# Per-token scalar chain of the first layer norm moved from GpSimd to VectorE, split into scheduled pieces, with the powers left on GpSimd

A Trainium2 kernel in raw Bass, reviewed for correctness before it was run.

## The reference

~~~python
import numpy as np
import jax
import jax.numpy as jnp
def _softmax(x, axis=-1):
    return jax.nn.softmax(x, axis=axis)
def _gelu(x):
    return jax.nn.gelu(x, approximate=True)
def _silu(x):
    return jax.nn.silu(x)
def _sigmoid(x):
    return jax.nn.sigmoid(x)
def _layernorm(x, axis=-1, eps=1e-05):
    m = jnp.mean(x, axis=axis, keepdims=True)
    v = jnp.var(x, axis=axis, keepdims=True)
    return (x - m) / jnp.sqrt(v + eps)
def _scatter_add(tgt, idx, src, axis=0):
    return tgt.at[idx].add(src)
def _segment_sum(src, seg, n):
    return jax.ops.segment_sum(src, seg, n)
kernel_name = 'mk_vit_tower_postln_d1_tok_img256_r4_409163'
def setup_inputs(seed: int=0):
    np.random.seed(seed)
    _w = jnp.asarray
    def _rec_inputs():
        import jax
        import jax.numpy as jnp
        _rk = jax.random.key(seed)
        x = -7.10856e-05 + 0.999911 * jax.random.normal(jax.random.fold_in(_rk, 1), (8, 64, 128, 64), jnp.float32)
        return x
    x = _rec_inputs()
    def _L0_tok_setup():
        import jax, jax.numpy as jnp
        import numpy as np
        PATCH_LEN = 16
        STRIDE = 8
        PAD = 8
        key = jax.random.key(seed)
        k1, k2 = jax.random.split(key)
        x = jax.random.normal(k1, (32, 64, 128, 64), dtype=jnp.float32)
        in_feat = 64 * (PATCH_LEN // 2 + 1) * 2
        W = jax.random.normal(k2, (64, in_feat), dtype=jnp.float32) * 0.02
        return {'x': x, 'W': W}
    _L0_tok_all = _L0_tok_setup()
    _L0_tok_in = {k: v for k, v in _L0_tok_all.items() if k in ('W',)}
    del _L0_tok_all
    def _L0_attn_setup():
        import jax, jax.numpy as jnp
        import numpy as np
        TEMPERATURE = 1.0
        W_BLEND = 0.8
        EPS = 1e-12
        def _l2norm(x):
            n = jnp.sqrt(jnp.sum(x * x, axis=-1, keepdims=True))
            return x / jnp.maximum(n, EPS)
        key = jax.random.key(seed)
        feats = jax.random.normal(key, (4, 512, 64), dtype=jnp.float32)
        return {'feats': feats}
    _L0_attn_all = _L0_attn_setup()
    _L0_attn_in = {k: v for k, v in _L0_attn_all.items() if k in ()}
    del _L0_attn_all
    def _L0_ffn_setup():
        import jax, jax.numpy as jnp
        import numpy as np
        NUM_EXPERTS = 8
        TOP_K = 2
        B, S, D = (8, 2048, 64)
        def _moe(tokens, router_w, w1, b1, w2, b2):
            N = tokens.shape[0]
            E = router_w.shape[0]
            logits = tokens.astype(jnp.float32) @ router_w.astype(jnp.float32).T
            probs = jax.nn.softmax(logits, axis=-1)
            rw, re = jax.lax.top_k(probs, TOP_K)
            if TOP_K > 1:
                rw = rw / jnp.maximum(rw.sum(-1, keepdims=True), 1e-12)
            rw = rw.astype(tokens.dtype)
            combine = jnp.zeros((N, E), tokens.dtype).at[jnp.arange(N)[:, None], re].set(rw)
            out = tokens
            for e in range(E):
                h = jax.nn.gelu(tokens @ w1[e] + b1[e], approximate=False)
                y = h @ w2[e] + b2[e]
                out = out + combine[:, e:e + 1] * y
            return out
        key = jax.random.key(seed)
        ks = jax.random.split(key, 4)
        scale = 1.0 / np.sqrt(D).astype(np.float32)
        return {'input_embeddings': jax.random.normal(ks[0], (B, S, D), jnp.float32), 'router_w': jax.random.normal(ks[1], (NUM_EXPERTS, D), jnp.float32) * scale, 'w1': jax.random.normal(ks[2], (NUM_EXPERTS, D, D), jnp.float32) * scale, 'b1': jnp.zeros((NUM_EXPERTS, D), jnp.float32), 'w2': jax.random.normal(ks[3], (NUM_EXPERTS, D, D), jnp.float32) * scale, 'b2': jnp.zeros((NUM_EXPERTS, D), jnp.float32)}
    _L0_ffn_all = _L0_ffn_setup()
    _L0_ffn_in = {k: v for k, v in _L0_ffn_all.items() if k in ('router_w', 'w1', 'b1', 'w2', 'b2')}
    del _L0_ffn_all
    return {'x': x, 'L0_tok_W': _L0_tok_in['W'], 'L0_ffn_router_w': _L0_ffn_in['router_w'], 'L0_ffn_w1': _L0_ffn_in['w1'], 'L0_ffn_b1': _L0_ffn_in['b1'], 'L0_ffn_w2': _L0_ffn_in['w2'], 'L0_ffn_b2': _L0_ffn_in['b2']}
def reference(x, L0_tok_W, L0_ffn_router_w, L0_ffn_w1, L0_ffn_b1, L0_ffn_w2, L0_ffn_b2):
    import jax
    import jax.numpy as jnp
    def _L0_tok_ref(x, W):
        import jax, jax.numpy as jnp
        import numpy as np
        PATCH_LEN = 16
        STRIDE = 8
        PAD = 8
        B, C, T, V = x.shape
        xp = jnp.pad(x, ((0, 0), (0, 0), (0, PAD), (0, 0)), mode='edge')
        Tp = T + PAD
        N = (Tp - PATCH_LEN) // STRIDE + 1
        idx = jnp.arange(N)[:, None] * STRIDE + jnp.arange(PATCH_LEN)[None, :]
        patches = xp[:, :, idx, :]
        patches = jnp.transpose(patches, (0, 4, 2, 3, 1))
        xf = jnp.fft.rfft(patches, axis=-2, norm='ortho')
        F = xf.shape[-2]
        x_real = xf.real.reshape(B, V, N, F * C)
        x_imag = xf.imag.reshape(B, V, N, F * C)
        x_emb = jnp.concatenate([x_real, x_imag], axis=-1)
        x_emb = x_emb @ W.T
        return x_emb.reshape(B, V * N, -1)
    def _L0_attn_ref(feats):
        import jax, jax.numpy as jnp
        import numpy as np
        TEMPERATURE = 1.0
        W_BLEND = 0.8
        EPS = 1e-12
        def _l2norm(x):
            n = jnp.sqrt(jnp.sum(x * x, axis=-1, keepdims=True))
            return x / jnp.maximum(n, EPS)
        B, N, C = feats.shape
        f = _l2norm(feats.reshape(B * N, C))
        scores = jnp.matmul(f, f.T) / TEMPERATURE
        attn = jax.nn.softmax(scores, axis=-1)
        feats_att = jnp.matmul(attn, f)
        feats_fcm = f * W_BLEND + feats_att * (1.0 - W_BLEND)
        return _l2norm(feats_fcm.reshape(B, N, C))
    def _L0_ffn_ref(input_embeddings, router_w, w1, b1, w2, b2):
        import jax, jax.numpy as jnp
        import numpy as np
        NUM_EXPERTS = 8
        TOP_K = 2
        B, S, D = (8, 2048, 64)
        def _moe(tokens, router_w, w1, b1, w2, b2):
            N = tokens.shape[0]
            E = router_w.shape[0]
            logits = tokens.astype(jnp.float32) @ router_w.astype(jnp.float32).T
            probs = jax.nn.softmax(logits, axis=-1)
            rw, re = jax.lax.top_k(probs, TOP_K)
            if TOP_K > 1:
                rw = rw / jnp.maximum(rw.sum(-1, keepdims=True), 1e-12)
            rw = rw.astype(tokens.dtype)
            combine = jnp.zeros((N, E), tokens.dtype).at[jnp.arange(N)[:, None], re].set(rw)
            out = tokens
            for e in range(E):
                h = jax.nn.gelu(tokens @ w1[e] + b1[e], approximate=False)
                y = h @ w2[e] + b2[e]
                out = out + combine[:, e:e + 1] * y
            return out
        b, s, d = input_embeddings.shape
        tokens = input_embeddings.reshape(b * s, d)
        return _moe(tokens, router_w, w1, b1, w2, b2).reshape(b, s, d)
    h = _L0_tok_ref(x, L0_tok_W)
    h = _layernorm(h + _L0_attn_ref(h), axis=-1)
    h = _layernorm(h + _L0_ffn_ref(h, L0_ffn_router_w, L0_ffn_w1, L0_ffn_b1, L0_ffn_w2, L0_ffn_b2), axis=-1)
    return h
_drawn_inputs = setup_inputs
def setup_inputs(seed=0):
    import zlib
    import numpy as np
    out = dict(_drawn_inputs(seed))
    spreads = {'L0_ffn_b1': (0.0, 0.332), 'L0_ffn_b2': (0.0, 0.1)}
    factors = {}
    for name, (base, spread) in spreads.items():
        noise = np.random.default_rng([zlib.crc32(name.encode()), seed]).standard_normal(out[name].shape)
        drawn = base * np.exp(spread * noise) if base else spread * noise
        out[name] = jnp.asarray(drawn.astype(out[name].dtype))
    for name, factor in factors.items():
        out[name] = (out[name] * factor).astype(out[name].dtype)
    return out
~~~

## The kernel before

This version passed the check below.

Parts that the change does not touch are left out, as marked.

~~~python
import math
from contextlib import ExitStack
import numpy as np
import concourse.bass as bass
from concourse import mybir
F32 = mybir.dt.float32
F16 = mybir.dt.float16
BF16 = mybir.dt.bfloat16
ALU = mybir.AluOpType
ACT = mybir.ActivationFunctionType
AX = mybir.AxisListType
B, C, T, V = 8, 64, 128, 64
PATCH, STRIDE = 16, 8
NP = (T + STRIDE - PATCH) // STRIDE + 1
NM = T // STRIDE
NF = 2 * (PATCH // 2 + 1)
FH = NF // 2
D = 64
E = 8
HALF = STRIDE // 2
BP = B // 2
NT = BP * NP
NTOK = 128 * NT
QC = 1024
NQ = NTOK // QC
PAIRS = NT // 2
BATCHES = ((0, 2), (2, 5), (5, 8))
BATCH_AT = (9, 21)
EARLY = 2
LATE_SQUARES = {2: 6, 3: 7}
LATE_HIGHS = {4: 5, 8: 6, 12: 7}
LATE_NORMS = {1: 6, 4: 7}
NS = NQ * NT
NC = NQ * PAIRS
SLOT_BANK = (0, 2)
def slot_of(s):
    return s % 2
def sums_bank(q):
    return 4 + 2 * ((q + 1) % 2)
def sums_part_at(q):
    return 17 if q < NQ - 1 else 3
def batch_of(g):
    return [n for n, (a, b) in enumerate(BATCHES) if a <= g < b][0]
(SUM_HH, LEAST, INV_H, MINUS_MEAN, MEAN8, VAR_H, VAR_S, COV, SUM8, OF_H, OF_S, VAR_OUT, INV_OUT, KAPPA, SHARE, DEN,
 SUM_SS, SUM_HS, NORM, INV, ALPHA, ONE, TWO, VAR) = range(24)
ROWS = 24
NPAIR = E // 2
G = 8
NG = NT // G
TP = G // 2
HID = NPAIR * 128
BLK = TP * 128
PARTS = 3
MASKS = 2 * PARTS
XR = 3
XLEN = NM * HALF * V
CONSTS = 128 + HALF * NF + E + D + 1 + G
LATE_CONSTS = 128 + MASKS + 128
def constants():
    c = np.zeros((128, CONSTS + HID + LATE_CONSTS), np.float32)
    c[:, 0:128] = np.eye(128)
    for half in range(2):
        for s in range(HALF):
            for f in range(PATCH // 2 + 1):
                a = 2 * math.pi * f * (HALF * half + s) / PATCH
                c[64 * half:64 * half + 64, 128 + NF * s + f] = math.cos(a) / math.sqrt(PATCH)
                c[64 * half:64 * half + 64, 128 + NF * s + NF // 2 + f] = -math.sin(a) / math.sqrt(PATCH)
    at = 128 + HALF * NF
    c[:, at:at + E] = np.arange(E) - E
    at += E
    for row in range(128):
        c[row, at:at + D] = -1.0 / D
        c[row, at + row % 64] += 1.0
    c[:, at + D] = 1.0 / 8
    at += D + 1
    c[:, at:at + G] = -0.5
    for e in range(E):
        for part in range(2):
            for n in range(2):
                c[64 * n + part * E + e, CONSTS + 64 * e:CONSTS + 64 * e + 64] = 0.5
    at = CONSTS + HID
    for n in range(2):
        rows = slice(64 * n, 64 * n + 64)
        c[rows, at + 64 * n:at + 64 * n + 64] = np.eye(64) - 1.0 / D
        for part in range(PARTS):
            first = 64 * n + 2 * E * part
            c[first:first + 2 * E, at + 128 + PARTS * n + part] = 0.5
            for row in range(first, first + 2 * E):
                c[row % E, at + 128 + MASKS + row] = 1.0
    return c
def tower(nc, x, W, router_w, w1, b1, w2, b2, consts, out):
    ctx = ExitStack()
    with ctx:
        def sb(name, shape, dt):
            return ctx.enter_context(nc.sbuf_tensor(name, shape, dt))
        def sem(name):
            return ctx.enter_context(nc.semaphore(name))
# ... lines 98 to 128 left out
        wpad = sb("wpad", [128, 128], F32)
        stat = sb("stat", [128, ROWS, NT], F32)
        halves_of = sb("halves_of", [128, NT], F32)
        rowsum = sb("rowsum", [128, NQ * NT], F32)
        rtmp = sb("rtmp", [128, 12, G * E], F32)
# ... lines 134 to 151 left out
        ps = ctx.enter_context(nc.psum_tensor("ps", [128, 4096], F32))
        def bank(i, n=1):
            return ps[:, 512 * i:512 * (i + n)]
        def part_bank(x, b):
            return bank(sums_bank(x) + b) if x < NQ - 1 else bank(5 + b)
        b2_rows = bank(6)[:, 256:256 + D]
        s_cst, s_self, s_wg, s_xe, s_w, s_w1r = (sem(n) for n in ("s_cst", "s_self", "s_wg", "s_xe", "s_w", "s_w1r"))
# ... lines 159 to 166 left out
        s_sc, s_pr, s_lo, s_straight, s_ph, s_pv, s_oev = (sem(n) for n in ("s_sc", "s_pr", "s_lo", "s_straight", "s_ph", "s_pv", "s_oev"))
        (s_mean, s_hc, s_hcsq, s_vh, s_at, s_spc, s_spq, s_cr, s_vs, s_cov, s_den, s_n2, s_inv, s_var, s_istd, s_ab, s_scaled, s_of_s, s_ln,
         s_htr, s_htev, s_lg, s_gap, s_route, s_centred, s_tanh, s_comb, s_ctr, s_cev, s_up, s_gelu, s_ex, s_hw, s_dn, s_yev, s_y, s_z,
         s_osq, s_var2, s_istd2, s_fin, s_out) = (sem(n) for n in (
             "s_mean", "s_hc", "s_hcsq", "s_vh", "s_at", "s_spc", "s_spq", "s_cr", "s_vs", "s_cov", "s_den", "s_n2", "s_inv", "s_var",
             "s_istd", "s_ab", "s_scaled", "s_of_s", "s_ln", "s_htr", "s_htev", "s_lg", "s_gap", "s_route", "s_centred", "s_tanh",
             "s_comb", "s_ctr", "s_cev", "s_up", "s_gelu", "s_ex", "s_hw", "s_dn", "s_yev", "s_y", "s_z", "s_osq",
             "s_var2", "s_istd2", "s_fin", "s_out"))
        s_ch = [sem(f"s_ch{i}") for i in range(3)]
        block = ctx.enter_context(nc.Block())
        def chained(eng, s, base=0):
            n = [0]
            def then(ins):
                n[0] += 1
                ins.then_inc(s, 1)
                eng.wait_ge(s, base + n[0])
            return then
        x_h = x.rearrange("b c (m h s) v -> b h c m (s v)", m=NM, h=2)
        out_t = out.rearrange("(bp b2) (v n) o -> bp b2 v n o", b2=2, n=NP)
        @block.sync
        def _(sp):
            sp.dma_start(wraw, W.rearrange("o (g c) -> o g c", c=C)).then_inc(s_wg, 16)
            def swapped(i):
                sp.wait_ge(s_hilo[i % 2], 16 * (i // 2 + 1))
                at = slice(1024 * i, 1024 * i + 1024)
                for rows in (0, 64):
                    sp.dma_start(lohi[64 - rows:128 - rows, at], hilo[rows:rows + 64, at]).then_inc(s_lohi[i % 2], 16)
            def transposed(i):
                sp.wait_ge(s_fs, i + 1)
                if i >= 1:
                    swapped(i - 1)
                if i >= 2:
                    sp.wait_ge(s_lohi[i % 2], 32 * (i // 2))
                sp.dma_start_transpose(hilo[:, 1024 * i:1024 * i + 1024].rearrange("p (j t) -> p j t", t=128),
                                       fs[:, G * i:G * i + G, :].rearrange("p j o -> p (j o)")).then_inc(s_hilo[i % 2], 16)
            for b in range(B):
                if b >= XR:
                    sp.wait_ge(s_prod, b - XR + 1)
                sp.dma_start(xring[0:64, b % XR, :, :, :].rearrange("p m s v -> p m (s v)"),
                             x_h[b, 0]).then_inc(s_xb[b % XR], 16)
            for i in range(NG):
                transposed(i)
            swapped(NG - 1)
            for g in range(NG):
                sp.wait_ge(s_fin, g + 1)
                n0 = g * G % NP
                for b2 in range(2):
                    sp.dma_start(out_t[g * G // NP, b2, :, n0:n0 + G, :],
                                 h[64 * b2:64 * b2 + 64, g * G:(g + 1) * G, :]).then_inc(s_out, 16)
            sp.wait_ge(s_out, 16 * 2 * NG)
        @block.gpsimd
        def _(pool):
            pool.memset(routers[:, :], 0.0).then_inc(s_zero, 1)
            pool.memset(comb[:, :, :, :], 0.0).then_inc(s_zero, 1)
            pool.memset(halves_of[:, :], -0.5).then_inc(s_zero, 1)
            pool.wait_ge(s_zero, 3)
            for half in range(2):
                rows = slice(64 * half, 64 * half + 64)
                pool.dma_start(xedge[rows], x[:, :, T - 1, :].rearrange("b c v -> c b v")).then_inc(s_xe, 16)
                pool.dma_start(w1s[rows].rearrange("p (e k) -> p e k", e=E),
                               w1.rearrange("e d k -> d e k")).then_inc(s_w, 16)
                with nc.allow_non_contiguous_dma(reason="512 floats"):
                    pool.dma_start(routers[rows, E * half:E * half + E], router_w.rearrange("e d -> d e")).then_inc(s_w, 16)
                pool.dma_start(w2s[rows], w2[half:E:2].rearrange("i k o -> k i o")).then_inc(s_w1r, 16)
                with nc.allow_non_contiguous_dma(reason="512 floats"):
                    pool.dma_start(b1s[rows], b1[half:E:2].rearrange("i k -> k i")).then_inc(s_w1r, 16)
            pool.dma_start(b2raw[:, :], b2).then_inc(s_b2r, 16)
            pool.wait_ge(s_cst, 16)
            nc.gpsimd.tensor_copy(ident16[:, :], ident).then_inc(s_id16, 1)
            pool.wait_ge(s_self, 32)
            nc.gpsimd.tensor_copy(sel[:, :], sel_f).then_inc(s_id16, 1)
            gt, pool_ts = nc.gpsimd.tensor_tensor, nc.gpsimd.tensor_scalar
            def sl(n):
                return slice(n * G, n * G + G)
            def wide(v):
                return v.unsqueeze(2).to_broadcast([128, G, D])
            for i in range(NG):
                pool.wait_ge(s_ss, i + 1)
                gt(stat[:, INV_H, sl(i)], stat[:, LEAST, sl(i)], minus_half, ALU.pow).then_inc(s_rt, 1)
                pool.wait_ge(s_rt, i + 1)
                gt(f[:, sl(i), :], h[:, sl(i), :], wide(stat[:, INV_H, sl(i)]), ALU.mult).then_inc(s_f, 1)
                pool.wait_ge(s_fhi, i + 1)
                gt(fs[:, sl(i), D:2 * D], f[:, sl(i), :], fs[:, sl(i), 0:D], ALU.subtract).then_inc(s_fs, 1)
            then = chained(pool, s_ch[2])
            def scalars(n):
                a, b = BATCHES[n]
                t = slice(a * G, b * G)
                def row(i):
                    return stat[:, i, t]
                halves = halves_of[:, t]
                pool.wait_ge(s_cov, b)
                pool.wait_ge(s_vh, min(b, NG))
                gt(row(SUM_SS), row(SUM8), row(SUM8), ALU.mult)
                gt(row(SUM_HS), row(SUM8), row(MEAN8), ALU.mult)
                pool_ts(row(KAPPA), row(INV_H), 0.8, None, ALU.mult)
                then(gt(row(TWO), row(COV), row(COV), ALU.add))
                gt(row(SUM_SS), row(SUM_SS), row(VAR_S), ALU.add)
                gt(row(NORM), row(KAPPA), row(SUM_HH), ALU.mult)
                then(gt(row(SUM_HS), row(SUM_HS), row(COV), ALU.add))
                then(gt(row(SUM_HS), row(SUM_HS), row(SUM_HS), ALU.add))
                pool.wait_ge(s_den, n + 1)
                then(pool_ts(row(SHARE), row(DEN), 1.0 - 0.8, None, ALU.mult))
                gt(row(SUM_SS), row(SUM_SS), row(SHARE), ALU.mult)
                then(gt(row(SUM_HS), row(SUM_HS), row(SHARE), ALU.mult))
                then(gt(row(NORM), row(NORM), row(SUM_HS), ALU.add))
                gt(row(SUM_SS), row(SUM_SS), row(SHARE), ALU.mult)
                then(gt(row(NORM), row(NORM), row(KAPPA), ALU.mult))
                then(gt(row(NORM), row(NORM), row(SUM_SS), ALU.add))
                pool_ts(row(NORM), row(NORM), 1e-24, None, ALU.max).then_inc(s_n2, 1)
                pool.wait_ge(s_n2, n + 1)
                gt(row(INV), row(NORM), halves, ALU.pow).then_inc(s_inv, 1)
                pool.wait_ge(s_inv, n + 1)
                gt(row(ALPHA), row(KAPPA), row(INV), ALU.mult)
                then(gt(row(SHARE), row(SHARE), row(INV), ALU.mult))
                gt(row(ONE), row(VAR_S), row(SHARE), ALU.mult)
                gt(row(TWO), row(TWO), row(SHARE), ALU.mult)
                then(pool_ts(row(ALPHA), row(ALPHA), 1.0, None, ALU.add))
                gt(row(ONE), row(ONE), row(SHARE), ALU.mult)
                then(gt(row(VAR), row(ALPHA), row(VAR_H), ALU.mult))
                then(gt(row(VAR), row(VAR), row(TWO), ALU.add))
                then(gt(row(VAR), row(VAR), row(ALPHA), ALU.mult))
                then(gt(row(VAR), row(VAR), row(ONE), ALU.add))
                pool_ts(row(VAR), row(VAR), 1.0 / D, 1e-5, ALU.mult, ALU.add).then_inc(s_var, 1)
                pool.wait_ge(s_var, n + 1)
                gt(row(VAR), row(VAR), halves, ALU.pow).then_inc(s_istd, 1)
                pool.wait_ge(s_istd, n + 1)
                gt(row(OF_H), row(ALPHA), row(VAR), ALU.mult)
                gt(row(OF_S), row(SHARE), row(VAR), ALU.mult).then_inc(s_ab, 1)
            for n in range(len(BATCHES)):
                scalars(n)
            for z in range(NG):
                pool.wait_ge(s_var2, z + 1)
                gt(stat[:, INV_OUT, sl(z)], stat[:, VAR_OUT, sl(z)], minus_half, ALU.pow).then_inc(s_istd2, 1)
                pool.wait_ge(s_istd2, z + 1)
                gt(h[:, sl(z), :], h[:, sl(z), :], wide(stat[:, INV_OUT, sl(z)]), ALU.mult).then_inc(s_fin, 1)
        @block.tensor
        def _(pe):
            mm = nc.tensor.matmul
            pe.wait_ge(s_cst, 16)
            pe.wait_ge(s_wg, 16)
            for g in range(NF):
                for rows in (0, 64):
                    last = mm(ps[rows:rows + 64, 2048 + D * g:2048 + D * g + D], wraw[:, g, :], ident[0:D, 0:D],
                              start=True, stop=True)
            last.then_inc(s_wfold, 1)
            def product(b, q, s):
                return mm(bank(2 * (b % 2) + q).rearrange("p (m v) -> p m v", v=V), weff[:, s, :],
                          xring[:, b % XR, 8 * q:8 * q + 8, s, :], start=(s == 0), stop=(s == HALF - 1))
            def loaded(b):
                pe.wait_ge(s_xb[b % XR], 16 * (b // XR + 1))
                pe.wait_ge(s_xc[b % XR], 16 * (b // XR + 1))
            def first_products():
                for s in range(HALF):
                    pe.wait_ge(s_weff, s + 1)
                    for b in range(2):
                        if s == 0:
                            loaded(b)
                        for q in range(2):
                            last = product(b, q, s)
                        if s == HALF - 1:
                            last.then_inc(s_prod, 1)
            def products(b):
                loaded(b)
                pe.wait_ge(s_prodev, b - 1)
                for q in range(2):
                    for s in range(HALF):
                        last = product(b, q, s)
                last.then_inc(s_prod, 1)
            def tokens(i):
                bp, n0 = i // 2, 8 * (i % 2)
                pe.wait_ge(s_prodev, 2 * bp + 2)
                pe.wait_ge(s_padev, 1)
                pe.wait_ge(s_b2, 1)
                if i >= 2:
                    pe.wait_ge(s_h, i - 1)
                for k in range(8):
                    for s in range(2):
                        last = mm(bank(4 + i % 2 * 2 + s)[:, 64 * k:64 * k + 64],
                                  prod[64 * s:64 * s + 64, bp, n0 + k + s, :, :].rearrange("p c v -> p (c v)"),
# ... lines 346 to 445 left out
            def up(u):
# ... lines 447 to 449 left out
                for r in range(2):
                    rows = slice(64 * r, 64 * r + 64)
                    last = mm(bank(r), w1s[rows, 128 * i:128 * i + 128], hT[rows, BLK * y:BLK * y + BLK],
                              start=True, stop=True)
# ... lines 454 to 494 left out
            def expand(u):
# ... lines 496 to 499 left out
                for r in range(2):
                    rows = slice(64 * r, 64 * r + 2 * E)
                    last = mm(bank(2 + r), sel[rows, 128 * i:128 * i + 128], combT[rows, y % 2, :], start=True, stop=True)
                last.then_inc(s_ex, 1)
# ... lines 504 to 550 left out
        def _(act):
# ... lines 552 to 587 left out
            def sl(n):
                return slice(n * G, n * G + G)
            def centred_squared(i):
                act.wait_ge(s_hc, i + 1)
                if i >= 1:
                    act.wait_ge(s_vh, i)
                a(sq_h, h[:, sl(i), :], ACT.Square).then_inc(s_hcsq, 1)
            def part(x, b):
                return part_bank(x, b)[:, 0:4 * (D + 1)].rearrange("p (k o) -> p k o", o=D + 1)[:, :, 0:D]
            def sums_copied(x, b):
                act.wait_ge(s_at, 2 * x + b + 1)
# ... lines 599 to 601 left out
            def sums_squared(x, b):
                if x == 0 and b == 0:
                    act.wait_ge(s_ss, NG)
                if x >= 1:
                    act.wait_ge(s_vs, x)
                act.wait_ge(s_spc, 2 * x + b + 1)
                t = slice(G * x + 4 * b, G * x + 4 * b + 4)
                a(sq_s[:, 4 * b:4 * b + 4, :], f[:, t, :], ACT.Square).then_inc(s_spq, 1)
            def sums_scaled(y, j0, j1):
                if j0 == 0:
                    act.wait_ge(s_ab, batch_of(y) + 1)
                    act.wait_ge(s_spc, 2 * y + 2)
                    act.wait_ge(s_cov, y + 1)
                for j in range(G * y + j0, G * y + j1):
                    last = a(f[:, j, :], f[:, j, :], ACT.Copy, scale=stat[:, OF_S, j:j + 1])
                if j1 == G:
                    last.then_inc(s_of_s, 1)
# ... lines 619 to 699 left out
        def _(dve):
            tt, ts, cp, red = nc.vector.tensor_tensor, nc.vector.tensor_scalar, nc.vector.tensor_copy, nc.vector.tensor_reduce
            stt = nc.vector.scalar_tensor_tensor
            def wide(v, n, d=D):
                return v.unsqueeze(2).to_broadcast([128, n, d])
            dve.wait_ge(s_wfold, 1)
            raw = ps[:, 2048:2048 + NF * D].rearrange("p (r f o) -> p r f o", r=2, o=D)
# ... lines 707 to 709 left out
            for s in range(HALF):
                taps = dft[:, s, :].rearrange("p (r f) -> p r f", r=2).unsqueeze(3).to_broadcast([128, 2, FH, D])
                w, v = wdft[s % 2], wsum[s % 2]
                folded(tt(w, raw, taps, ALU.mult), 5 * s + 1)
                folded(tt(v[:, 0:FH], w[:, 0], w[:, 1], ALU.add), 5 * s + 2)
                folded(tt(v[:, FH:FH + 4], v[:, 0:4], v[:, 4:8], ALU.add), 5 * s + 3)
                folded(tt(v[:, 0:2], v[:, FH:FH + 2], v[:, FH + 2:FH + 4], ALU.add), 5 * s + 4)
                folded(tt(v[:, 2], v[:, 0], v[:, 8], ALU.add), 5 * s + 5)
                tt(weff[:, s, 0:D], v[:, 2], v[:, 1], ALU.add)
                tt(weff[:, s, D:2 * D], v[:, 2], v[:, 1], ALU.subtract).then_inc(s_weff, 1)
            dve.wait_ge(s_weff, HALF)
            red(wpad[:, :], weff[:, :, :].rearrange("p s k -> p k s"), AX.X, ALU.add).then_inc(s_wpad, 1)
            then = chained(dve, s_ch[0])
            dve.wait_ge(s_self, 32)
            dve.wait_ge(s_b2c, 1)
            then(cp(b2f[:, 0, :], b2_rows))
            for part in range(PARTS):
                then(cp(b2p[:, part, :], b2f[:, part, :]))
                if part + 1 < PARTS:
                    then(tt(b2f[:, part + 1, :], b2f[:, part, :], b2p[:, part, :], ALU.subtract))
            for n in range(2):
                at = PARTS * n
                then(ts(b2f[:, 3, :], b2p[:, 0, :], part_mask[:, at:at + 1], None, ALU.mult))
                then(stt(b2f[:, 3, :], b2p[:, 1, :], part_mask[:, at + 1:at + 2], b2f[:, 3, :], ALU.mult, ALU.add))
                then(stt(b2s[:, n, :], b2p[:, 2, :], part_mask[:, at + 2:at + 3], b2f[:, 3, :], ALU.mult, ALU.add))
            nc.vector.engine_nop().then_inc(s_b2, 1)
            def tokens_out(i):
# ... lines 737 to 739 left out
            def norms(i):
                sl = slice(G * i, G * i + G)
                dve.wait_ge(s_sqf, i + 1)
                then(red(stat[:, SUM_HH, sl], squares[:, i % 2], AX.X, ALU.add))
                ts(stat[:, LEAST, sl], stat[:, SUM_HH, sl], 1e-24, None, ALU.max).then_inc(s_ss, 1)
            for b in range(2, B):
                tokens_out(b - 2)
                norms(b - 2)
            tokens_out(B - 2)
            tokens_out(B - 1)
            def low_part(s):
                dve.wait_ge(s_pr, s + 1)
                if s >= 8:
                    dve.wait_ge(s_pv, s // 4 - 1)
                tt(probs_lo[:, s % 8, :], probs[:, s % 8, :], probs[:, s % 8, :].bitcast(BF16)[:, 1:2 * QC:2],
                   ALU.subtract).then_inc(s_lo, 1)
            def sums_out(q):
                dve.wait_ge(s_pv, (q + 1) * PAIRS // 2)
                cp(outT[:, q * QC:q * QC + QC], bank(sums_bank(q), 2)).then_inc(s_oev, 1)
            then = chained(dve, s_ch[1])
            def sl(n):
                return slice(n * G, n * G + G)
            def mean(i):
                if i == 0:
                    dve.wait_ge(s_f, NG)
                then(red(stat[:, SUM8, sl(i)], h[:, sl(i), :], AX.X, ALU.add))
                ts(stat[:, MEAN8, sl(i)], stat[:, SUM8, sl(i)], 8.0 / D, None, ALU.mult)
                ts(stat[:, MINUS_MEAN, sl(i)], stat[:, SUM8, sl(i)], -1.0 / D, None, ALU.mult).then_inc(s_mean, 1)
            def centred(i):
                dve.wait_ge(s_mean, i + 1)
                tt(h[:, sl(i), :], h[:, sl(i), :], wide(stat[:, MINUS_MEAN, sl(i)], G), ALU.add).then_inc(s_hc, 1)
            def token_variance(i):
                dve.wait_ge(s_hcsq, i + 1)
                red(stat[:, VAR_H, sl(i)], sq_h, AX.X, ALU.add).then_inc(s_vh, 1)
            def sums_crossed(x, b):
                t = slice(G * x + 4 * b, G * x + 4 * b + 4)
                dve.wait_ge(s_spc, 2 * x + b + 1)
                dve.wait_ge(s_hc, x + 1)
                if x >= 1:
                    dve.wait_ge(s_cov, x)
                part = part_bank(x, b)[:, 0:4 * (D + 1)].rearrange("p (k o) -> p k o", o=D + 1)
                cp(stat[:, SUM8, t].unsqueeze(2), part[:, :, D:D + 1])
                tt(by_s[:, 4 * b:4 * b + 4, :], h[:, t, :], f[:, t, :], ALU.mult).then_inc(s_cr, 1)
            def sums_variance(x):
                dve.wait_ge(s_spq, 2 * x + 2)
                red(stat[:, VAR_S, sl(x)], sq_s, AX.X, ALU.add).then_inc(s_vs, 1)
            def covariance(x):
                dve.wait_ge(s_cr, 2 * x + 2)
                red(stat[:, COV, sl(x)], by_s, AX.X, ALU.add).then_inc(s_cov, 1)
            def denominators(n):
                t = slice(BATCHES[n][0] * G, BATCHES[n][1] * G)
                then(red(stat[:, DEN, t], rowsum[:, :].rearrange("p (q k) -> p k q", q=NQ)[:, t, :], AX.X, ALU.add))
                nc.vector.reciprocal(stat[:, DEN, t], stat[:, DEN, t]).then_inc(s_den, 1)
            def scaled(y):
                dve.wait_ge(s_ab, batch_of(y) + 1)
                tt(h[:, sl(y), :], h[:, sl(y), :], wide(stat[:, OF_H, sl(y)], G), ALU.mult).then_inc(s_scaled, 1)
            def normed(y):
                dve.wait_ge(s_scaled, y + 1)
                dve.wait_ge(s_of_s, y + 1)
                tt(h[:, sl(y), :], h[:, sl(y), :], f[:, sl(y), :], ALU.add).then_inc(s_ln, 1)
            def final_variance(z):
                dve.wait_ge(s_osq, z + 1)
                then(red(stat[:, VAR_OUT, sl(z)], sq_o, AX.X, ALU.add))
                ts(stat[:, VAR_OUT, sl(z)], stat[:, VAR_OUT, sl(z)], 1.0 / D, 1e-5, ALU.mult, ALU.add).then_inc(s_var2, 1)
            def by_tile(v):
                return v.rearrange("p (t e) -> p t e", e=E)
            def R(i):
                return by_tile(rtmp[:, i, :])
            def of_tile(i):
                return wide(rsmall[:, i, :], G, E)
            numbers = enum.unsqueeze(1).to_broadcast([128, G, E])
            STEPS = 13
            NEEDS = {1: 0, 2: 1, 3: 2, 4: 3, 5: 4, 6: 5, 7: 6, 8: 7, 9: 7, 10: 8, 11: 10, 12: 11, 13: 12}
            def logits_out(y):
                dve.wait_ge(s_lg, y + 1)
                logits = by_tile(bank(7)[:, 0:G * E])
                then(red(rsmall[:, 0, :], logits, AX.X, ALU.max))
                tt(R(0), logits, of_tile(0), ALU.subtract).then_inc(s_centred, 1)
            def route(y, step):
                copies = combine[:, y % 2, :, 0:2 * E * PARTS].rearrange("p j (c e) -> p j c e", e=2 * E)
                high, low = copies[:, :, :, 0:E], copies[:, :, :, E:2 * E]
                if step in NEEDS:
                    dve.wait_ge(s_route, STEPS * y + NEEDS[step] + 1)
                else:
                    dve.wait_ge(s_centred, y + 1)
                if step == 0:
                    stt(R(2), R(0), 0.0, numbers, ALU.is_equal, ALU.mult).then_inc(s_route, 1)
                if step == 1:
                    red(rsmall[:, 1, :], R(2), AX.X, ALU.min).then_inc(s_route, 1)
                if step == 2:
                    tt(R(3), numbers, of_tile(1), ALU.is_equal).then_inc(s_route, 1)
                if step == 3:
                    stt(R(4), R(3), -1e30, R(0), ALU.mult, ALU.add).then_inc(s_route, 1)
                if step == 4:
                    red(rsmall[:, 2, :], R(4), AX.X, ALU.max).then_inc(s_gap, 1)
                    dve.wait_ge(s_gap, y + 1)
                    tt(R(5), R(4), of_tile(2), ALU.is_equal).then_inc(s_route, 1)
                if step == 5:
                    tt(R(6), R(5), numbers, ALU.mult).then_inc(s_route, 1)
                if step == 6:
                    red(rsmall[:, 4, :], R(6), AX.X, ALU.min).then_inc(s_route, 1)
                if step == 7:
                    tt(R(7), numbers, of_tile(4), ALU.is_equal).then_inc(s_route, 1)
                if step == 8:
                    tt(R(8), R(7), R(3), ALU.subtract).then_inc(s_route, 1)
                if step == 9:
                    tt(R(9), R(7), R(3), ALU.add).then_inc(s_route, 1)
                if step == 10:
                    dve.wait_ge(s_tanh, y + 1)
                    tt(R(10), R(8), of_tile(3), ALU.mult).then_inc(s_route, 1)
                if step == 11:
                    tt(R(11), R(10), R(9), ALU.add).then_inc(s_route, 1)
                if step == 12:
                    if y >= 2:
                        dve.wait_ge(s_ctr, y - 1)
                    cp(high, R(11).unsqueeze(2).to_broadcast([128, G, PARTS, E])).then_inc(s_route, 1)
                if step == 13:
                    tt(low, R(11).unsqueeze(2).to_broadcast([128, G, PARTS, E]), high, ALU.subtract).then_inc(s_comb, 1)
            def weigh(u, r):
                dve.wait_ge(s_gelu, 2 * u + r + 1)
                dve.wait_ge(s_ex, u + 1)
                if u >= 2:
                    dve.wait_ge(s_dn, u - 1)
                i = (2 * u + r) % 4
                tt(hidc[:, i, :], hid[:, i, :], bank(2 + r), ALU.mult).then_inc(s_hw, 1)
            def result_added(z):
                dve.wait_ge(s_y, z + 1)
                stt(h[:, sl(z), :], h[:, sl(z), :], 2.0, bank(5).rearrange("p (j o) -> p j o", o=D),
                    ALU.mult, ALU.add).then_inc(s_z, 1)
            STEPS_OF = {2: ((), (0,)), 3: ((1,), (2, 3)), 4: ((4,), (5,)), 5: ((6,), (7, 8)), 6: ((9, 10), (11,)), 7: ((12,), (13,))}
            def beside(q, t):
                if q <= NG // 2:
                    i = 2 * q - 2 + t // 10
                    if t in (3, 10):
                        mean(i)
                    if t in (5, 12):
                        centred(i)
                    if t in (8, 15):
                        token_variance(i)
                at = t - sums_part_at(q)
                if at in (1, 4):
                    sums_crossed(q - 1, at // 4)
                if at == 7:
                    sums_variance(q - 1)
                if at == 8:
                    covariance(q - 1)
                if q == NQ - 1:
                    if t in BATCH_AT:
                        denominators(BATCH_AT.index(t))
                    if t == 16:
                        scaled(0)
                    if t == 20:
                        normed(0)
                    if t == 23:
                        scaled(1)
                        logits_out(0)
                    if t == 24:
                        route(0, 0)
                        route(0, 1)
                    if t == 25:
                        route(0, 2)
                        route(0, 3)
                    if t == 26:
                        route(0, 4)
                        normed(1)
                    if t == 27:
                        route(0, 5)
                        route(0, 6)
                    if t == 28:
                        route(0, 7)
                        route(0, 8)
                    if t == 29:
                        route(0, 9)
                        route(0, 10)
                    if t == 30:
                        route(0, 11)
                        route(0, 12)
                    if t == 31:
                        route(0, 13)
            for s in range(NS):
                q, k = s // NT, s % NT
                if s in LATE_NORMS:
                    norms(LATE_NORMS[s])
                if q > 0 and k == 4:
                    sums_out(q - 1)
                low_part(s)
                if q >= 1 and k % 2:
                    beside(q, k // 2)
            sums_out(NQ - 1)
            for g in range(NG + 1):
                for s in range(8):
                    u, y, q, z = 4 * g + s // 2, g + 2, g + 1, g - 1
                    steps = STEPS_OF.get(s, ((), ())) if q < NG else ((), ())
                    if s % 2 == 1 and u < 4 * NG:
                        weigh(u, 0)
                    if s % 2 == 0 and 1 <= u <= 4 * NG:
                        weigh(u - 1, 1)
                    if g == 0 and s in (1, 3):
                        sums_crossed(NQ - 1, s // 2)
                    if g == 0 and s == 4:
                        sums_variance(NQ - 1)
                        covariance(NQ - 1)
                        denominators(2)
                    if s == 2 and q < NG:
                        logits_out(q)
                    for step in steps[0]:
                        route(q, step)
                    if s == 1 and y < NG:
                        scaled(y)
                    if s == 4 and z >= 0:
                        result_added(z)
                    for step in steps[1]:
                        route(q, step)
                    if s == 6 and z >= 0:
                        final_variance(z)
                    if s == 6 and y < NG:
                        normed(y)
_INS = ["x", "L0_tok_W", "L0_ffn_router_w", "L0_ffn_w1", "L0_ffn_b1", "L0_ffn_w2", "L0_ffn_b2"]
def kernel(**inputs):
    import numpy as _np
    import concourse.bacc as _bacc
    from concourse import mybir as _mybir
    from concourse.bass_utils import run_bass_kernel_spmd as _run
    nc = _bacc.Bacc("TRN2", target_bir_lowering=False, num_devices=1)
    arrays, args = {}, []
    for name in _INS:
        a = _np.ascontiguousarray(inputs[name])
        arrays[f"in_{name}_dram"] = a
        args.append(nc.dram_tensor(f"in_{name}_dram", a.shape, _mybir.dt.from_np(a.dtype), kind="ExternalInput").ap())
    c = constants()
    arrays["consts_dram"] = c
    args.append(nc.dram_tensor("consts_dram", c.shape, _mybir.dt.from_np(c.dtype), kind="ExternalInput").ap())
    args.append(nc.dram_tensor("out_dram", (B, V * NP, D), _mybir.dt.float32, kind="ExternalOutput").ap())
    tower(nc, *args)
    r = _run(nc, [arrays], core_ids=[0])
    return r.results[0]["out_dram"]
~~~

## The change

The long chain of small row operations that turns the token and attention sums into `OF_H` and `OF_S` ran on GpSimd, which is slow for elementwise work. The change moves that arithmetic to VectorE as `scalars(n, piece)`, six short pieces per batch threaded between the steps of `beside` and of the expert loop, so that the score pipeline keeps flowing. GpSimd keeps only the two `ALU.pow` calls in `powers(n)`, handing over through `s_n2`/`s_inv` and `s_var`/`s_istd`. A new row `ISTD` holds the second power, so that `VAR` is not overwritten in place.

~~~diff
--- before.py
+++ after.py
@@ -41,10 +41,10 @@
     return 17 if q < NQ - 1 else 3
 def batch_of(g):
     return [n for n, (a, b) in enumerate(BATCHES) if a <= g < b][0]
 (SUM_HH, LEAST, INV_H, MINUS_MEAN, MEAN8, VAR_H, VAR_S, COV, SUM8, OF_H, OF_S, VAR_OUT, INV_OUT, KAPPA, SHARE, DEN,
- SUM_SS, SUM_HS, NORM, INV, ALPHA, ONE, TWO, VAR) = range(24)
-ROWS = 24
+ SUM_SS, SUM_HS, NORM, INV, ALPHA, ONE, TWO, VAR, ISTD) = range(25)
+ROWS = 25
 NPAIR = E // 2
 G = 8
 NG = NT // G
 TP = G // 2
@@ -234,9 +234,9 @@
             pool.wait_ge(s_cst, 16)
             nc.gpsimd.tensor_copy(ident16[:, :], ident).then_inc(s_id16, 1)
             pool.wait_ge(s_self, 32)
             nc.gpsimd.tensor_copy(sel[:, :], sel_f).then_inc(s_id16, 1)
-            gt, pool_ts = nc.gpsimd.tensor_tensor, nc.gpsimd.tensor_scalar
+            gt = nc.gpsimd.tensor_tensor
             def sl(n):
                 return slice(n * G, n * G + G)
             def wide(v):
                 return v.unsqueeze(2).to_broadcast([128, G, D])
@@ -246,55 +246,17 @@
                 pool.wait_ge(s_rt, i + 1)
                 gt(f[:, sl(i), :], h[:, sl(i), :], wide(stat[:, INV_H, sl(i)]), ALU.mult).then_inc(s_f, 1)
                 pool.wait_ge(s_fhi, i + 1)
                 gt(fs[:, sl(i), D:2 * D], f[:, sl(i), :], fs[:, sl(i), 0:D], ALU.subtract).then_inc(s_fs, 1)
-            then = chained(pool, s_ch[2])
-            def scalars(n):
+            def powers(n):
                 a, b = BATCHES[n]
                 t = slice(a * G, b * G)
-                def row(i):
-                    return stat[:, i, t]
-                halves = halves_of[:, t]
-                pool.wait_ge(s_cov, b)
-                pool.wait_ge(s_vh, min(b, NG))
-                gt(row(SUM_SS), row(SUM8), row(SUM8), ALU.mult)
-                gt(row(SUM_HS), row(SUM8), row(MEAN8), ALU.mult)
-                pool_ts(row(KAPPA), row(INV_H), 0.8, None, ALU.mult)
-                then(gt(row(TWO), row(COV), row(COV), ALU.add))
-                gt(row(SUM_SS), row(SUM_SS), row(VAR_S), ALU.add)
-                gt(row(NORM), row(KAPPA), row(SUM_HH), ALU.mult)
-                then(gt(row(SUM_HS), row(SUM_HS), row(COV), ALU.add))
-                then(gt(row(SUM_HS), row(SUM_HS), row(SUM_HS), ALU.add))
-                pool.wait_ge(s_den, n + 1)
-                then(pool_ts(row(SHARE), row(DEN), 1.0 - 0.8, None, ALU.mult))
-                gt(row(SUM_SS), row(SUM_SS), row(SHARE), ALU.mult)
-                then(gt(row(SUM_HS), row(SUM_HS), row(SHARE), ALU.mult))
-                then(gt(row(NORM), row(NORM), row(SUM_HS), ALU.add))
-                gt(row(SUM_SS), row(SUM_SS), row(SHARE), ALU.mult)
-                then(gt(row(NORM), row(NORM), row(KAPPA), ALU.mult))
-                then(gt(row(NORM), row(NORM), row(SUM_SS), ALU.add))
-                pool_ts(row(NORM), row(NORM), 1e-24, None, ALU.max).then_inc(s_n2, 1)
                 pool.wait_ge(s_n2, n + 1)
-                gt(row(INV), row(NORM), halves, ALU.pow).then_inc(s_inv, 1)
-                pool.wait_ge(s_inv, n + 1)
-                gt(row(ALPHA), row(KAPPA), row(INV), ALU.mult)
-                then(gt(row(SHARE), row(SHARE), row(INV), ALU.mult))
-                gt(row(ONE), row(VAR_S), row(SHARE), ALU.mult)
-                gt(row(TWO), row(TWO), row(SHARE), ALU.mult)
-                then(pool_ts(row(ALPHA), row(ALPHA), 1.0, None, ALU.add))
-                gt(row(ONE), row(ONE), row(SHARE), ALU.mult)
-                then(gt(row(VAR), row(ALPHA), row(VAR_H), ALU.mult))
-                then(gt(row(VAR), row(VAR), row(TWO), ALU.add))
-                then(gt(row(VAR), row(VAR), row(ALPHA), ALU.mult))
-                then(gt(row(VAR), row(VAR), row(ONE), ALU.add))
-                pool_ts(row(VAR), row(VAR), 1.0 / D, 1e-5, ALU.mult, ALU.add).then_inc(s_var, 1)
+                gt(stat[:, INV, t], stat[:, NORM, t], halves_of[:, t], ALU.pow).then_inc(s_inv, 1)
                 pool.wait_ge(s_var, n + 1)
-                gt(row(VAR), row(VAR), halves, ALU.pow).then_inc(s_istd, 1)
-                pool.wait_ge(s_istd, n + 1)
-                gt(row(OF_H), row(ALPHA), row(VAR), ALU.mult)
-                gt(row(OF_S), row(SHARE), row(VAR), ALU.mult).then_inc(s_ab, 1)
+                gt(stat[:, ISTD, t], stat[:, VAR, t], halves_of[:, t], ALU.pow).then_inc(s_istd, 1)
             for n in range(len(BATCHES)):
-                scalars(n)
+                powers(n)
             for z in range(NG):
                 pool.wait_ge(s_var2, z + 1)
                 gt(stat[:, INV_OUT, sl(z)], stat[:, VAR_OUT, sl(z)], minus_half, ALU.pow).then_inc(s_istd2, 1)
                 pool.wait_ge(s_istd2, z + 1)
@@ -789,8 +751,51 @@
             def denominators(n):
                 t = slice(BATCHES[n][0] * G, BATCHES[n][1] * G)
                 then(red(stat[:, DEN, t], rowsum[:, :].rearrange("p (q k) -> p k q", q=NQ)[:, t, :], AX.X, ALU.add))
                 nc.vector.reciprocal(stat[:, DEN, t], stat[:, DEN, t]).then_inc(s_den, 1)
+            def scalars(n, piece):
+                a, b = BATCHES[n]
+                t = slice(a * G, b * G)
+                def row(i):
+                    return stat[:, i, t]
+                if piece == 0:
+                    dve.wait_ge(s_cov, b)
+                    dve.wait_ge(s_vs, b)
+                    dve.wait_ge(s_den, n + 1)
+                    ts(row(SHARE), row(DEN), 1.0 - 0.8, None, ALU.mult)
+                    ts(row(KAPPA), row(INV_H), 0.8, None, ALU.mult)
+                    tt(row(SUM_SS), row(SUM8), row(SUM8), ALU.mult)
+                    then(tt(row(SUM_HS), row(SUM8), row(MEAN8), ALU.mult))
+                if piece == 1:
+                    tt(row(SUM_SS), row(SUM_SS), row(VAR_S), ALU.add)
+                    tt(row(SUM_HS), row(SUM_HS), row(COV), ALU.add)
+                    then(tt(row(NORM), row(KAPPA), row(SUM_HH), ALU.mult))
+                    tt(row(SUM_SS), row(SUM_SS), row(SHARE), ALU.mult)
+                    then(stt(row(SUM_HS), row(SUM_HS), 2.0, row(SHARE), ALU.mult, ALU.mult))
+                if piece == 2:
+                    then(tt(row(NORM), row(NORM), row(SUM_HS), ALU.add))
+                    tt(row(SUM_SS), row(SUM_SS), row(SHARE), ALU.mult)
+                    then(tt(row(NORM), row(NORM), row(KAPPA), ALU.mult))
+                    then(tt(row(NORM), row(NORM), row(SUM_SS), ALU.add))
+                    ts(row(NORM), row(NORM), 1e-24, None, ALU.max).then_inc(s_n2, 1)
+                if piece == 3:
+                    dve.wait_ge(s_inv, n + 1)
+                    tt(row(ALPHA), row(KAPPA), row(INV), ALU.mult)
+                    then(tt(row(SHARE), row(SHARE), row(INV), ALU.mult))
+                    tt(row(ONE), row(VAR_S), row(SHARE), ALU.mult)
+                    stt(row(TWO), row(COV), 2.0, row(SHARE), ALU.mult, ALU.mult)
+                    then(ts(row(ALPHA), row(ALPHA), 1.0, None, ALU.add))
+                if piece == 4:
+                    tt(row(ONE), row(ONE), row(SHARE), ALU.mult)
+                    then(tt(row(VAR), row(ALPHA), row(VAR_H), ALU.mult))
+                    then(tt(row(VAR), row(VAR), row(TWO), ALU.add))
+                    then(tt(row(VAR), row(VAR), row(ALPHA), ALU.mult))
+                    then(tt(row(VAR), row(VAR), row(ONE), ALU.add))
+                    ts(row(VAR), row(VAR), 1.0 / D, 1e-5, ALU.mult, ALU.add).then_inc(s_var, 1)
+                if piece == 5:
+                    dve.wait_ge(s_istd, n + 1)
+                    tt(row(OF_H), row(ALPHA), row(ISTD), ALU.mult)
+                    tt(row(OF_S), row(SHARE), row(ISTD), ALU.mult).then_inc(s_ab, 1)
             def scaled(y):
                 dve.wait_ge(s_ab, batch_of(y) + 1)
                 tt(h[:, sl(y), :], h[:, sl(y), :], wide(stat[:, OF_H, sl(y)], G), ALU.mult).then_inc(s_scaled, 1)
             def normed(y):
@@ -866,8 +871,9 @@
                 dve.wait_ge(s_y, z + 1)
                 stt(h[:, sl(z), :], h[:, sl(z), :], 2.0, bank(5).rearrange("p (j o) -> p j o", o=D),
                     ALU.mult, ALU.add).then_inc(s_z, 1)
             STEPS_OF = {2: ((), (0,)), 3: ((1,), (2, 3)), 4: ((4,), (5,)), 5: ((6,), (7, 8)), 6: ((9, 10), (11,)), 7: ((12,), (13,))}
+            PIECE_AT = (1, 2, 3, 5, 6, 8)
             def beside(q, t):
                 if q <= NG // 2:
                     i = 2 * q - 2 + t // 10
                     if t in (3, 10):
@@ -883,10 +889,13 @@
                     sums_variance(q - 1)
                 if at == 8:
                     covariance(q - 1)
                 if q == NQ - 1:
-                    if t in BATCH_AT:
-                        denominators(BATCH_AT.index(t))
+                    for n, first in enumerate(BATCH_AT):
+                        if t == first:
+                            denominators(n)
+                        if t - first in PIECE_AT:
+                            scalars(n, PIECE_AT.index(t - first))
                     if t == 16:
                         scaled(0)
                     if t == 20:
                         normed(0)
@@ -953,8 +962,12 @@
                     if s == 6 and z >= 0:
                         final_variance(z)
                     if s == 6 and y < NG:
                         normed(y)
+                    if g == 0 and 4 <= s < 7:
+                        scalars(2, s - 4)
+                    if g == 1 and s in (1, 2, 5):
+                        scalars(2, {1: 3, 2: 4, 5: 5}[s])
 _INS = ["x", "L0_tok_W", "L0_ffn_router_w", "L0_ffn_w1", "L0_ffn_b1", "L0_ffn_w2", "L0_ffn_b2"]
 def kernel(**inputs):
     import numpy as _np
     import concourse.bacc as _bacc
~~~

## The check

The check is the build for the chip, then a run in the instruction-level simulator with its race detector on. The run must end, and the outputs must be finite and agree with the reference within bounds. The ways it can end:

A. it passes
B. a data race: two accesses to the same memory (SBUF, PSUM or DRAM) that nothing orders, a PSUM bank conflict among them
C. a semaphore race: a wait that different increments can meet, or an increment or clear that is not ordered with a wait and can change what the wait sees
D. deadlock or hang: instructions wait on each other for ever, whether the build finds the cycle, the simulator stops, or the run times out
E. NaN or inf turns up in an output or on the way
F. wrong values: finite, but they differ from the reference by more than the check allows
G. a read of memory that was never written or still holds another tile's data, or an access out of bounds
H. the build refuses the kernel: no space, an operand or instruction that the hardware rules do not allow, or a check of the builder such as low-precision accumulation
I. the chip stops the program with an error

## The review, before the run

**Who raises `s_ab` (highest risk).** Before the change GpSimd raised `s_ab`, so VectorE could wait on it anywhere behind its own increments of `s_cov`, `s_vh` and `s_den` that GpSimd's `scalars(n)` waited for. Now VectorE raises it itself, in piece 5: `tt(row(OF_S), row(SHARE), row(ISTD), ALU.mult).then_inc(s_ab, 1)`. Every VectorE wait on `s_ab` must therefore come later in VectorE's own program than the piece that raises it.

NT = 64, NQ = 8 and NG = 8. `beside(q, k // 2)` runs for odd k, so t goes 0..31 in order. At q = 7, `BATCH_AT = (9, 21)` and `PIECE_AT = (1, 2, 3, 5, 6, 8)`.

- Batch 0: `denominators(0)` at t = 9, then pieces 0 to 5 at t = 10, 11, 12, 14, 15, 17.
- Batch 1: `denominators(1)` at t = 21, then pieces at t = 22, 23, 24, 26, 27, 29.
- The unchanged line `if t == 16: scaled(0)` begins with `dve.wait_ge(s_ab, batch_of(y) + 1)`, that is `s_ab >= 1`.

At t = 16, `t - first` is 7, which is not in `PIECE_AT`. No piece runs there, and `s_ab` is still 0. The only increment that could satisfy the wait is in piece 5 at t = 17, behind the wait in the same in-order stream. No other code shown raises `s_ab`; ACT only waits on it in `sums_scaled`.

VectorE therefore stops for ever at s = 7·64 + 33 = 481. `low_part` stops with it. GpSimd finishes the powers of batch 0 and then waits for `s_n2 >= 2`. ACT's `sums_scaled(0)` waits on the same `s_ab`, and SyncE waits on `s_fin`. Nothing breaks the cycle.

**Other schedule points.**
- `scaled(1)` at t = 23 follows piece 5 of batch 0 and would be safe.
- `scaled(2)` needs `s_ab >= 2`. It runs at g = 0, s = 1, after t = 29.
- `scaled(5)` runs at g = 3, after piece 5 of batch 2 at g = 1, s = 5.
- For batch 2, `covariance(7)` and `denominators(2)` come before piece 0 in the same trip (g = 0, s = 4).

**GpSimd handshake.** Piece 2 raises `s_n2` at t = 12, and piece 3 waits for `s_inv` at t = 14. Piece 4 raises `s_var` at t = 15, and piece 5 waits for `s_istd` at t = 17. Each GpSimd power waits only on an earlier VectorE piece, so there is no cycle here.

**Races before the stop.**
- `s_cov` and `s_vs` stand at 6 or more by then, above the 2 that batch 0 needs.
- `DEN` is covered by `s_den`.
- `INV_H` from GpSimd is covered by `dve.wait_ge(s_f, NG)` in `mean`.
- The wait on `s_vh` is gone, but `VAR_H` is written by VectorE itself, and many later `then` waits lie between that write and piece 4.
- Within the pieces, each dependent read follows a `then` on the producer or on a later VectorE instruction.
- `then` here is the `s_ch[1]` chain. VectorE alone increments it and waits on each count, so it raises no semaphore race.

**Numerics.** `stt(..., 2.0, row(SHARE), ALU.mult, ALU.mult)` gives 2·(SUM_HS)·SHARE and 2·COV·SHARE, as the old doubling and product did. `SUM_SS` still gets `SHARE` twice. The variance polynomial is unchanged, and `ISTD` replaces the power in place.

**Space and build.** One more row of `stat` costs 64·4 = 256 bytes per partition. The operands are ordinary fp32 SBUF rows starting at partition 0. Some allocations are not visible, so a small chance of overflow remains.

**Least trusted place.** It is the `scaled(0)` call at t = 16, set against piece 5 at t = 17.

A 2%, B 2%, C 1%, D 91%, E 0.5%, F 1%, G 0.5%, H 1.5%, I 0.5%

Forecast: D

## The result

The version deadlocked.

~~~text
DeadlockException: Deadlock detected!
simulate(): machine quiescent with 53 timeline(s) still parked — deadlock:
  core 0 I-113: parked on SemWait { wait: SyncWait { sync_type: semaphore, id: 184, ant_name: Some("s_fin"), wait_mode: sem_ge_imm, wait_value: Some(1), wait_reg: None }, receive_overhead_ns: 0 }
  core 0 I-13398: parked on DeviceAcquire { device: Engine { engine: PE, component: WAIT_STAGE }, role: OTHER, parts: DeviceParts { mask: 65535, mode: 0 } }
  core 0 I-13398: parked on SemWait { wait: SyncWait { sync_type: semaphore, id: 138, ant_name: Some("s_pr"), wait_mode: sem_ge_imm, wait_value: Some(483), wait_reg: None }, receive_overhead_ns: 29 }
  core 0 I-13399: parked on DeviceAcquire { device: Engine { engine: PE, component: WAIT_STAGE }, role: OTHER, parts: DeviceParts { mask: 65535, mode: 0 } }
  core 0 I-13400: parked on DeviceAcquire { device: Engine { engine: PE, component: WAIT_STAGE }, role: OTHER, parts: DeviceParts { mask: 65535, mode: 0 } }
  core 0 I-13401: parked on DeviceAcquire { device: Engine { engine: PE, component: WAIT_STAGE }, role: OTHER, parts: DeviceParts { mask: 65535, mode: 0 } }
  core 0 I-13402: parked on DeviceAcquire { device: Engine { engine: PE, component: WAIT_STAGE }, role: OTHER, parts: DeviceParts { mask: 65535, mode: 0 } }
  core 0 I-13403: parked on DeviceAcquire { device: Engine { engine: PE, component: WAIT_STAGE }, role: OTHER, parts: DeviceParts { mask: 65535, mode: 0 } }
  core 0 I-13404: parked on DeviceAcquire { device: Engine { engine: PE, component: WAIT_STAGE }, role: OTHER, parts: DeviceParts { mask: 65535, mode: 0 } }
  core 0 I-13405: parked on DeviceAcquire { device: Engine { engine: PE, component: WAIT_STAGE }, role: OTHER, parts: DeviceParts { mask: 65535, mode: 0 } }
  core 0 I-13414: parked on DeviceAcquire { device: Engine { engine: PE, component: WAIT_STAGE }, role: OTHER, parts: DeviceParts { mask
~~~

## The repair

A later version passed the same check. Against the failing version:

~~~diff
--- before.py
+++ after.py
@@ -19,19 +19,19 @@
 E = 8
 HALF = STRIDE // 2
 BP = B // 2
 NT = BP * NP
 NTOK = 128 * NT
 QC = 1024
 NQ = NTOK // QC
 PAIRS = NT // 2
 BATCHES = ((0, 2), (2, 5), (5, 8))
-BATCH_AT = (9, 21)
+BATCH_AT = (7, 20)
 EARLY = 2
 LATE_SQUARES = {2: 6, 3: 7}
 LATE_HIGHS = {4: 5, 8: 6, 12: 7}
 LATE_NORMS = {1: 6, 4: 7}
 NS = NQ * NT
 NC = NQ * PAIRS
 SLOT_BANK = (0, 2)
 def slot_of(s):
     return s % 2
~~~

## Why

**Fault.** The change moves the only shown increment of `s_ab` from GpSimd to VectorE. An unchanged VectorE wait for it comes earlier in VectorE's own program.

**Code order.** In `beside`, t = `k // 2` on odd k, and the lines concerned run at q = 7. With `BATCH_AT = (9, 21)` and `PIECE_AT = (1, 2, 3, 5, 6, 8)`, the pieces of batch 0 fall at t = 10, 11, 12, 14, 15 and 17.

- The waiter is `scaled(0)` at t = 16 (k = 33, s = 448 + 33 = 481). It begins with `dve.wait_ge(s_ab, batch_of(y) + 1)`, that is `s_ab >= 1`.
- The holder is piece 5 at t = 17 (k = 35, s = 483). It ends `tt(row(OF_S), row(SHARE), row(ISTD), ALU.mult).then_inc(s_ab, 1)`.

The waiter stands first, on the same engine, so VectorE waits for its own later instruction. In the old version GpSimd raised `s_ab` and needed for it only VectorE increments that come before t = 16, so `scaled(0)` could simply wait at that place.

**The tool's message.**

- To reach `scaled(0)`, VectorE has passed `low_part(481)`, which needs `s_pr >= 482`. The list shows a PE instruction parked on `s_pr` with `wait_value: Some(483)`. With VectorE there, `s_pr` stopped at 482, which fits a stop in trip 481.
- The line with `s_fin` and `wait_value: Some(1)` is SyncE's `sp.wait_ge(s_fin, g + 1)` at g = 0, far downstream.
- No `s_ab` line appears in the part of the list that is printed.

**Repair.** `BATCH_AT = (7, 20)` is the whole of it. The entry 7 puts the pieces of batch 0 at t = 8, 9, 10, 12, 13 and 15. Piece 5 now precedes `scaled(0)` by one step of t (two trips of s), so the wait can be met. This cures the order; no wait was removed.

The first entry can hardly go lower. Batch 0 reads `rowsum` for k = 0..15 of q = 7. At t = 7 (k = 15), `low_part(463)` has just waited for `s_pr >= 464`. This assumes that `s_pr` also covers the row sums; the lines that write them are left out.

An entry of 8 should also break this cycle. Piece 5 would fall at t = 16, and the loop over `BATCH_AT` stands above `if t == 16:`. Not run.

The second entry, 20, does not bear on VectorE's wait in `scaled(0)`. With 21, piece 5 of batch 1 came at t = 29, and the first VectorE wait for `s_ab >= 2` is `scaled(2)` in the expert loop, later still. Moving the first entry alone was not run.

**Not settled.** What held `s_pr` at 482 is not shown. ACT's `sums_scaled` also waits on `s_ab`, but the place of its calls and the lines that raise `s_pr` are left out.

If ACT parked on `s_ab` at that point, a second cycle lay beside the first. Piece 5 at s = 483 comes after `low_part(483)`, which needs `s_pr >= 484`. Moving `scaled(0)` to a later trip would then not have been enough (not run). The repair also covers this case, since piece 5 at s = 479 needs only `s_pr >= 480`.

## On a chip

It would hang on a chip too: VectorE's queue is strict FIFO by the Trainium skill's PSUM page, so the increment behind the unmet wait never issues. The skill's page on debugging hangs lists unsatisfiable semaphore waits as a kernel-level cause; an execute that outlives its timeout comes back as `NRT_TIMEOUT` or as status 1204. No chip run is shown.

## The review in hindsight

The forecast was right. The deciding step was to note that `s_ab` had changed its producer, to require every VectorE wait on it to follow piece 5, and then to lay `PIECE_AT` on `BATCH_AT` in numbers. That set t = 16 against t = 17 and gave trip 481, which fits the parked wait for `s_pr` at 483.

One gap is real. The review says that ACT's `sums_scaled(0)` "waits on the same `s_ab`" but treats it only as a further victim. ACT may itself hold back steps that VectorE needs before it reaches piece 5. The call sites of `sums_scaled` are left out, so the review could not have decided this; it could have named it as a second possible cycle.

## What to carry to other kernels

When work that raises a semaphore moves to another engine, list every wait on that semaphore in the new engine's own program. Each such wait must now come, in code order, after every increment it needs from that engine, where before it only had to be met eventually. If the work is cut into pieces by trip numbers, write out the trip of the last piece next to the trip of the first consumer. Check also whether other engines that wait on it hold back something the new producer needs on its way there.
